# A change to a kernel

A Trainium2 kernel in raw Bass. Each change is traced through the code before it is run; then its result is given, and at the end why.

## The inputs

From the reference program:

~~~python
kernel_name = 'mk_cond_resid_d2_seqx_r8_54fb96'
~~~

The reference program's inputs, by name, type and shape:

~~~text
x: float32 [8, 256, 128]
cond_8: float32 [8, 8]
L0_cond_W_up: float32 [8, 256, 128]
L0_cond_b_up: float32 [8, 256]
L0_cond_W_gate: float32 [8, 256, 128]
L0_cond_b_gate: float32 [8, 256]
L0_cond_W_down: float32 [8, 128, 256]
L0_cond_b_down: float32 [8, 128]
L1_cond_skill_gate: float32 [8, 128, 512]
L1_cond_skill_up: float32 [8, 128, 512]
L1_cond_skill_down: float32 [8, 512, 128]
L1_cond_shared_gate: float32 [128, 512]
L1_cond_shared_up: float32 [128, 512]
L1_cond_shared_down: float32 [512, 128]
~~~

## The kernel

This version passes the check below.

~~~python
from contextlib import ExitStack
import concourse.bass as bass
from concourse import mybir
F32 = mybir.dt.float32
F32R = mybir.dt.float32r
U32 = mybir.dt.uint32
ALU = mybir.AluOpType
ACT = mybir.ActivationFunctionType
AXX = mybir.AxisListType.X
B, S, D = 8, 256, 128
E, TOP_K = 8, 2
H0, H1 = 256, 512
P = 128
C0, C1 = H0 // P, H1 // P
SCALE = 1.0 / 12
UP0, GATE0, DOWN0 = 0, H0, 2 * H0
BUP0 = DOWN0 + C0 * D
BGATE0 = BUP0 + C0
BDOWN0 = BGATE0 + C0
W0 = BUP0
R0 = BDOWN0 + 1
GATE1, UP1, DOWN1 = 0, H1, 2 * H1
W1 = DOWN1 + C1 * D
W0_PIECES = ((0, DOWN0), (DOWN0, W0))
W1_PIECES = ((0, DOWN1), (DOWN1, W1))
MLPS = TOP_K + 1
HALF = 2
STEPS = MLPS * C1 // HALF
H_RING = 3
PS_RING = 2
LAG = 2
AHEAD = 2
assert STEPS % H_RING == 0 and STEPS % PS_RING == 0
UP_AT, TANH_AT, SIGMOID_AT, SILU_AT, PRODUCT_AT, ROUND_AT, REST_AT, DOWN_AT = 1, 2, 2, 3, 4, 5, 5, 5
RESIDUAL_AT, X_HI_AT, X_LO_AT = 0, 1, 2
BIAS_AT = 1
ROUNDS_AT = {0: ("w0", 0), 1: (0, 0), 2: ("w0", 1), 3: (1, 0), 4: (0, 1), 5: (1, 1)}
WARM_UP = 28
def program(nc, x_t, cond, w0_packed, w1_packed, shared_packed, out_t):
    ctx = ExitStack()
    with ctx:
        def sb(name, shape, dt=F32):
            return ctx.enter_context(nc.sbuf_tensor(name, shape, dt))
        def ps(name):
            return ctx.enter_context(nc.psum_tensor(name, [P, 512], F32))
        def sem(name):
            return ctx.enter_context(nc.semaphore(name))
        cond_sb = sb("cond_sb", [P, B, E])
        top_v = sb("top_v", [P, B, E])
        top_i = sb("top_i", [P, B * E], U32)
        top_d = sb("top_d", [P, B, E])
        top_e = sb("top_e", [P, B, E])
        row_a = sb("row_a", [P, B])
        row_b = sb("row_b", [P, B])
        rw = sb("rw", [P, B, TOP_K])
        rw_n = sb("rw_n", [P, B, TOP_K])
        rw_t = sb("rw_t", [P, B, TOP_K])
        mix = sb("mix", [P, B * TOP_K])
        x = sb("x", [P, B * S])
        x_hi = sb("x_hi", [P, B * S], F32R)
        x_lo = sb("x_lo", [P, B * S], F32R)
        x1 = sb("x1", [P, B * S])
        x1_hi = sb("x1_hi", [P, B * S], F32R)
        x1_lo = sb("x1_lo", [P, B * S], F32R)
        w0_raw = [sb(f"w0_raw{j}", [P, R0]) for j in range(2)]
        w0_hi = [sb(f"w0_hi{j}", [P, W0], F32R) for j in range(2)]
        w0_lo = [sb(f"w0_lo{j}", [P, W0], F32R) for j in range(2)]
        bias0 = [sb(f"bias0_{j}", [P, R0 - BUP0]) for j in range(2)]
        half_bup0 = [sb(f"half_bup0_{j}", [P, C0]) for j in range(2)]
        w1_raw = [sb(f"w1_raw{k}", [P, W1]) for k in range(MLPS)]
        w1_hi = [sb(f"w1_hi{k}", [P, W1], F32R) for k in range(MLPS)]
        w1_lo = [sb(f"w1_lo{k}", [P, W1], F32R) for k in range(MLPS)]
        tanh0 = sb("tanh0", [P, C0 * S])
        sigmoid0 = sb("sigmoid0", [P, C0 * S])
        silu0 = [sb(f"silu0_{j}", [P, C0 * S]) for j in range(2)]
        h0 = [sb(f"h0_{j}", [P, C0 * S]) for j in range(2)]
        h0_hi = sb("h0_hi", [P, C0 * S], F32R)
        h0_lo = sb("h0_lo", [P, C0 * S], F32R)
        gelu_h = [sb(f"gelu_h1_{r}", [P, HALF * S]) for r in range(H_RING)]
        h = [sb(f"h1_{r}", [P, HALF * S]) for r in range(H_RING)]
        h_hi = [sb(f"h1_hi{r}", [P, HALF * S], F32R) for r in range(H_RING)]
        h_lo = [sb(f"h1_lo{r}", [P, HALF * S], F32R) for r in range(H_RING)]
        zeros_w = sb("zeros_w", [P, P], F32R)
        zeros_m = sb("zeros_m", [P, 512], F32R)
        table_in = sb("table_in", [P, 1])
        table_out = sb("table_out", [P, 2])
        gate1_ps = [ps(f"gate1_ps{r}") for r in range(PS_RING)]
        up1_ps = [ps(f"up1_ps{r}") for r in range(PS_RING)]
        out1_ps = ps("out1_ps")
        up0_ps, gate0_ps, out0_ps = ps("up0_ps"), ps("gate0_ps"), ps("out0_ps")
        def slot0(b):
            return int(isinstance(b, int) and b == 1)
        def loads0(b):
            return 1 if isinstance(b, int) and b < 2 else b
        def banks0(b):
            return (gate1_ps[1], up1_ps[1]) if slot0(b) else (up0_ps, gate0_ps)
        x_loaded = [sem(f"x_loaded{n}") for n in range(2)]
        w0_loaded = [sem(f"w0_loaded{j}") for j in range(2)]
        w1_loaded = [sem(f"w1_loaded{k}") for k in range(MLPS)]
        routed = sem("routed")
        route_step = sem("route_step")
        top_d_done = sem("top_d_done")
        top_e_done = sem("top_e_done")
        zeroed = sem("zeroed")
        x_hi_done = sem("x_hi_done")
        x_lo_first = sem("x_lo_first")
        x_lo_done = sem("x_lo_done")
        w0_hi_done = sem("w0_hi_done")
        w0_lo_first = sem("w0_lo_first")
        w0_lo_done = sem("w0_lo_done")
        bias0_ready = sem("bias0_ready")
        up0_ready = sem("up0_ready")
        gate0_ready = sem("gate0_ready")
        silu0_first = sem("silu0_first")
        tanh0_done = sem("tanh0_done")
        silu0_step = sem("silu0_step")
        h0_done = sem("h0_done")
        h0_hi_done = sem("h0_hi_done")
        h0_lo_done = sem("h0_lo_done")
        out0_ready = sem("out0_ready")
        x1_done = sem("x1_done")
        x1_hi_done = sem("x1_hi_done")
        x1_lo_done = sem("x1_lo_done")
        w1_hi_done = sem("w1_hi_done")
        w1_split = [[sem(f"w1_{what}_split{k}") for what in ("gate_up", "down")] for k in range(MLPS)]
        gate1_ready = sem("gate1_ready")
        up1_ready = sem("up1_ready")
        gelu_done = sem("gelu_done")
        h_done = sem("h_done")
        h_hi_done = sem("h_hi_done")
        h_lo_done = sem("h_lo_done")
        down_done = sem("down_done")
        y_done = sem("y_done")
        stored = sem("stored")
        cond_loaded = sem("cond_loaded")
        def row(t, b):
            return t[:, bass.ds(b * S, S)]
        def chunk(t, c):
            return t[:, c * S:(c + 1) * S]
        block = ctx.enter_context(nc.Block())
        @block.sync
        def _(sp):
            sp.dma_start(cond_sb[:, :, :].rearrange("p b e -> p (b e)"),
                         cond.partition_broadcast(P)).then_inc(cond_loaded, 16)
            def load0(b):
                sp.wait_ge(routed, b + 1)
                if b >= AHEAD:
                    if b == AHEAD:
                        sp.wait_ge(w0_lo_first, AHEAD + 1)
                        sp.wait_ge(bias0_ready, 2)
                    else:
                        sp.wait_ge(w0_lo_done, 2 * (b - AHEAD))
                        sp.wait_ge(bias0_ready, 2 * b)
                expert = sp.value_load(top_i[0:1, b * E:b * E + 1], min_val=0, max_val=E - 1)
                sp.dma_start(w0_raw[slot0(b)][:, :],
                             w0_packed[bass.ds(expert, 1), :, :].rearrange("e p n -> (e p) n")
                             ).then_inc(w0_loaded[slot0(b)], 16)
            def load1(b, k):
                sp.wait_ge(routed, b + 1)
                if b:
                    sp.wait_ge(w1_split[k][1], b)
                expert = sp.value_load(top_i[0:1, b * E + k:b * E + k + 1], min_val=0, max_val=E - 1)
                sp.dma_start(w1_raw[k][:, :],
                             w1_packed[bass.ds(expert, 1), :, :].rearrange("e p n -> (e p) n")
                             ).then_inc(w1_loaded[k], 16)
            def store(b):
                sp.wait_ge(y_done, b + 1)
                sp.dma_start(out_t[:, b * S:(b + 1) * S], row(x, b)).then_inc(stored, 16)
            for b in range(AHEAD):
                load0(b)
            for k in range(TOP_K):
                load1(0, k)
            sp.dma_start(x[:, AHEAD * S:B * S], x_t[:, AHEAD * S:B * S]).then_inc(x_loaded[1], 16)
            load0(AHEAD)
            sp.dma_start(w1_raw[TOP_K][:, :], shared_packed).then_inc(w1_loaded[TOP_K], 16)
            load1(1, 0)
            for b in range(B):
                if b + 1 < B:
                    load1(b + 1, 1)
                if b:
                    store(b - 1)
                if b + AHEAD + 1 < B:
                    load0(b + AHEAD + 1)
                if b + 2 < B:
                    load1(b + 2, 0)
            store(B - 1)
            sp.wait_ge(stored, 16 * B)
        @block.gpsimd
        def _(pool):
            def rest_w0(n, pieces):
                lo, hi = W0_PIECES[n]
                pool.wait_ge(w0_hi_done, pieces)
                nc.gpsimd.tensor_tensor(w0_lo[0][:, lo:hi], w0_raw[0][:, lo:hi], w0_hi[0][:, lo:hi].bitcast(F32),
                                        ALU.subtract).then_inc(w0_lo_done, 1)
            def rest_w1(k, n, pieces):
                lo, hi = W1_PIECES[n]
                pool.wait_ge(w1_hi_done, pieces)
                nc.gpsimd.tensor_tensor(w1_lo[k][:, lo:hi], w1_raw[k][:, lo:hi], w1_hi[k][:, lo:hi].bitcast(F32),
                                        ALU.subtract).then_inc(w1_split[k][n], 1)
            def rest_x(b):
                pool.wait_ge(x_hi_done, b - AHEAD + 2)
                nc.gpsimd.tensor_tensor(row(x_lo, b), row(x, b), row(x_hi, b).bitcast(F32),
                                        ALU.subtract).then_inc(x_lo_done, 1)
            def layer1(b, first=0, with0=True, with1=True):
                pieces1 = (b * TOP_K + MLPS) * 2
                for s in range(first, STEPS):
                    k, n = ROUNDS_AT[s]
                    if k == "w0" and with0:
                        rest_w0(n, (b + AHEAD) * 2 + n + 1)
                    elif k != "w0" and with1:
                        rest_w1(k, n, pieces1 + TOP_K * n + k + 1)
                    if first and 0 < s < B - AHEAD:
                        rest_x(AHEAD + s)
            for k in range(TOP_K):
                for n in range(2):
                    rest_w1(k, n, 2 * k + n + 1)
            rest_w1(TOP_K, 0, 2 * TOP_K + 1)
            rest_w0(0, AHEAD * 2 + 1)
            rest_x(AHEAD)
            rest_w1(TOP_K, 1, 2 * TOP_K + 2)
            layer1(0, first=1)
            with pool.Fori(1, B - AHEAD) as b:
                layer1(b)
            for b in range(B - AHEAD, B - 1):
                layer1(b, with0=False)
        @block.scalar
        def _(act):
            act.dma_start(x[:, 0:AHEAD * S], x_t[:, 0:AHEAD * S]).then_inc(x_loaded[0], 16)
            act.wait_ge(x_loaded[0], 16)
            nc.scalar.copy(x_hi[:, 0:AHEAD * S], x[:, 0:AHEAD * S]).then_inc(x_hi_done, 1)
            act.wait_ge(top_d_done, 1)
            nc.scalar.activation(top_e[:, :, :], top_d[:, :, :], ACT.Exp).then_inc(top_e_done, 1)
            act.wait_ge(zeroed, 1)
            nc.scalar.activation(table_out[:, 0:1], table_in[:, :], ACT.Silu)
            def round_x(b):
                if b == AHEAD:
                    act.wait_ge(x_loaded[1], 16)
                nc.scalar.copy(row(x_hi, b), row(x, b)).then_inc(x_hi_done, 1)
            def round_w0(b, n):
                j, (lo, hi) = slot0(b), W0_PIECES[n]
                if n == 0:
                    act.wait_ge(w0_loaded[j], loads0(b) * 16)
                if not isinstance(b, int) or b >= AHEAD:
                    act.wait_ge((gate0_ready, out0_ready)[n], b)
                nc.scalar.copy(w0_hi[j][:, lo:hi], w0_raw[j][:, lo:hi]).then_inc(w0_hi_done, 1)
            def round_w1(b, k, n, first=False):
                lo, hi = W1_PIECES[n]
                if n == 0:
                    act.wait_ge(w1_loaded[k], b * 16 + 16)
                if not first:
                    act.wait_ge((up1_ready, down_done)[n], (b - 1) * STEPS + 2 * (k + 1))
                nc.scalar.copy(w1_hi[k][:, lo:hi], w1_raw[k][:, lo:hi]).then_inc(w1_hi_done, 1)
            def silu(b):
                j, (up_ps, _) = slot0(b), banks0(b)
                act.wait_ge(bias0_ready, (b + 1) * 2)
                act.wait_ge(up0_ready, b + 1)
                for c in range(C0):
                    nc.scalar.activation(chunk(silu0[j], c), chunk(up_ps, c), ACT.Silu,
                                         bias=bias0[j][:, c:c + 1]).then_inc(silu0_first, 1)
            def half_tanh(b):
                j, (up_ps, _) = slot0(b), banks0(b)
                act.wait_ge(bias0_ready, (b + 1) * 2)
                act.wait_ge(up0_ready, b + 1)
                for c in range(C0):
                    ins = nc.scalar.activation(chunk(tanh0, c), chunk(up_ps, c), ACT.Tanh,
                                               bias=half_bup0[j][:, c:c + 1], scale=0.5)
                ins.then_inc(tanh0_done, 1)
            def round_h0(b):
                act.wait_ge(h0_done, (b + 1) * C0)
                act.wait_ge(out0_ready, b)
                nc.scalar.copy(h0_hi[:, :], h0[0][:, :]).then_inc(h0_hi_done, C0)
            def round_h0_first(b):
                if b:
                    act.wait_ge(out0_ready, b)
                for c in range(C0):
                    act.wait_ge(h0_done, b * C0 + c + 1)
                    nc.scalar.copy(chunk(h0_hi, c), chunk(h0[slot0(b)], c)).then_inc(h0_hi_done, 1)
            def gelu(n, s):
                act.wait_ge(gate1_ready, n + 1)
                nc.scalar.activation(gelu_h[s % H_RING][:, :], gate1_ps[s % PS_RING][:, :],
                                     ACT.Gelu_apprx_tanh).then_inc(gelu_done, 1)
            def round_h(n, s):
                act.wait_ge(h_done, n + 1)
                nc.scalar.copy(h_hi[s % H_RING][:, :], h[s % H_RING][:, :]).then_inc(h_hi_done, 1)
            def layer1(b, first=0, with0=True, last=False):
                for s in range(STEPS):
                    if s + 1 < STEPS or not last:
                        gelu(b * STEPS + s + 1, (s + 1) % STEPS)
                    round_h(b * STEPS + s, s)
                    if s == ROUND_AT and with0:
                        round_h0(b + AHEAD)
                    k, n = ROUNDS_AT[s]
                    if s < first:
                        pass
                    elif k == "w0" and with0:
                        round_w0(b + AHEAD, n)
                    elif k != "w0" and not last:
                        round_w1(b + 1, k, n)
                    if s == TANH_AT and with0:
                        half_tanh(b + AHEAD)
                    if first and 0 < s < B - AHEAD:
                        round_x(AHEAD + s)
            for n in range(2):
                for b in range(AHEAD):
                    round_w0(b, n)
            silu(0)
            round_h0_first(0)
            round_w1(0, 0, 0, first=True)
            silu(1)
            round_w1(0, 0, 1, first=True)
            round_h0_first(1)
            round_w1(0, 1, 0, first=True)
            nc.scalar.activation(table_out[:, 1:2], table_in[:, :], ACT.Gelu_apprx_tanh)
            round_w1(0, 1, 1, first=True)
            gelu(0, 0)
            round_w1(0, TOP_K, 0, first=True)
            round_w0(AHEAD, 0)
            round_x(AHEAD)
            round_w1(0, TOP_K, 1, first=True)
            layer1(0, first=1)
            with act.Fori(1, B - AHEAD) as b:
                layer1(b)
            for b in range(B - AHEAD, B):
                layer1(b, with0=False, last=b == B - 1)
        @block.vector
        def _(dve):
            nc.vector.memset(table_in[:, :], 0.0)
            nc.vector.memset(zeros_w[:, :].bitcast(F32), 0.0)
            nc.vector.memset(zeros_m[:, :].bitcast(F32), 0.0).then_inc(zeroed, 1)
            dve.wait_ge(cond_loaded, 16)
            steps = [0]
            def step(ins):
                ins.then_inc(route_step, 1)
                steps[0] += 1
                dve.wait_ge(route_step, steps[0])
            for b in range(B):
                step(nc.vector.max(top_v[:, b, :], cond_sb[:, b, :]))
                nc.vector.max_index(top_i[:, b * E:(b + 1) * E], top_v[:, b, :], cond_sb[:, b, :]).then_inc(routed, 1)
            nc.vector.tensor_tensor(top_d[:, :, :], top_v[:, :, :], top_v[:, :, 0:1].to_broadcast([P, B, E]),
                                    ALU.subtract).then_inc(top_d_done, 1)
            dve.wait_ge(x_hi_done, 1)
            nc.vector.tensor_tensor(x_lo[:, 0:AHEAD * S], x[:, 0:AHEAD * S], x_hi[:, 0:AHEAD * S].bitcast(F32),
                                    ALU.subtract).then_inc(x_lo_first, 1)
            def weigh():
                dve.wait_ge(top_e_done, 1)
                step(nc.vector.reduce_sum(row_a[:, :], top_e[:, :, :], AXX))
                step(nc.vector.reciprocal(row_b[:, :], row_a[:, :]))
                step(nc.vector.tensor_tensor(rw[:, :, :], top_e[:, :, 0:TOP_K],
                                             row_b[:, :].unsqueeze(2).to_broadcast([P, B, TOP_K]), ALU.mult))
                step(nc.vector.reduce_sum(row_a[:, :], rw[:, :, :], AXX))
                step(nc.vector.reciprocal(row_b[:, :], row_a[:, :]))
                step(nc.vector.tensor_tensor(rw_n[:, :, :], rw[:, :, :],
                                             row_b[:, :].unsqueeze(2).to_broadcast([P, B, TOP_K]), ALU.mult))
                step(nc.vector.tensor_scalar(rw_t[:, :, :], rw_n[:, :, :], 1.0 - SCALE, None, ALU.mult))
                step(nc.vector.scalar_tensor_tensor(mix[:, :].rearrange("p (b k) -> p b k", k=TOP_K), rw_n[:, :, :],
                                                    SCALE, rw_t[:, :, :], ALU.mult, ALU.add))
            def rest_w0(b, n):
                lo, hi = W0_PIECES[n]
                dve.wait_ge(w0_hi_done, AHEAD * n + b + 1)
                nc.vector.tensor_tensor(w0_lo[b][:, lo:hi], w0_raw[b][:, lo:hi],
                                        w0_hi[b][:, lo:hi].bitcast(F32), ALU.subtract).then_inc(w0_lo_first, 1)
            def copy_bias(b):
                j = slot0(b)
                dve.wait_ge(w0_loaded[j], loads0(b) * 16)
                nc.vector.tensor_copy(bias0[j][:, :], w0_raw[j][:, BUP0:R0]).then_inc(bias0_ready, 1)
                nc.vector.tensor_scalar(half_bup0[j][:, :], w0_raw[j][:, BUP0:BUP0 + C0], 0.5, None,
                                        ALU.mult).then_inc(bias0_ready, 1)
            def sigmoid(b):
                dve.wait_ge(tanh0_done, b - AHEAD + 1)
                nc.vector.tensor_scalar(sigmoid0[:, :], tanh0[:, :], 0.5, 0.5, ALU.mult, ALU.add
                                        ).then_inc(silu0_step, 1)
            def silu(b):
                j, (up_ps, _) = slot0(b), banks0(b)
                dve.wait_ge(silu0_step, (b - AHEAD) * 2 + 1)
                for c in range(C0):
                    ins = nc.vector.scalar_tensor_tensor(chunk(silu0[0], c), chunk(up_ps, c), bias0[j][:, c:c + 1],
                                                         chunk(sigmoid0, c), ALU.add, ALU.mult)
                ins.then_inc(silu0_step, 1)
            def product0(b):
                j, (_, gate_ps) = slot0(b), banks0(b)
                dve.wait_ge(gate0_ready, b + 1)
                for c in range(C0):
                    if isinstance(b, int) and b < AHEAD:
                        dve.wait_ge(silu0_first, b * C0 + c + 1)
                    elif c == 0:
                        dve.wait_ge(silu0_step, (b - AHEAD) * 2 + 2)
                    nc.vector.scalar_tensor_tensor(chunk(h0[slot0(b)], c), chunk(gate_ps, c),
                                                   bias0[j][:, C0 + c:C0 + c + 1],
                                                   chunk(silu0[j], c), ALU.add, ALU.mult).then_inc(h0_done, 1)
            def rest_h0(b):
                dve.wait_ge(h0_hi_done, (b + 1) * C0)
                nc.vector.tensor_tensor(h0_lo[:, :], h0[0][:, :], h0_hi[:, :].bitcast(F32),
                                        ALU.subtract).then_inc(h0_lo_done, C0)
            def rest_h0_first(b):
                for c in range(C0):
                    dve.wait_ge(h0_hi_done, b * C0 + c + 1)
                    nc.vector.tensor_tensor(chunk(h0_lo, c), chunk(h0[slot0(b)], c), chunk(h0_hi, c).bitcast(F32),
                                            ALU.subtract).then_inc(h0_lo_done, 1)
            def residual0(b):
                dve.wait_ge(out0_ready, b + 1)
                nc.vector.scalar_tensor_tensor(row(x1, b), out0_ps[:, 0:S], bias0[slot0(b)][:, 2 * C0:2 * C0 + 1],
                                               row(x, b), ALU.add, ALU.add).then_inc(x1_done, 1)
            def round_x1(b):
                dve.wait_ge(x1_done, b + 1)
                nc.vector.tensor_copy(row(x1_hi, b), row(x1, b)).then_inc(x1_hi_done, 1)
            def rest_x1(b):
                dve.wait_ge(x1_hi_done, b + 1)
                nc.vector.tensor_tensor(row(x1_lo, b), row(x1, b), row(x1_hi, b).bitcast(F32),
                                        ALU.subtract).then_inc(x1_lo_done, 1)
            def product(n, b, s):
                r, k = s % H_RING, s * HALF // C1
                dve.wait_ge(up1_ready, n + 1)
                dve.wait_ge(gelu_done, n + 1)
                if k < TOP_K:
                    ins = nc.vector.scalar_tensor_tensor(h[r][:, :], gelu_h[r][:, :],
                                                         mix[:, bass.ds(b * TOP_K + k, 1)],
                                                         up1_ps[s % PS_RING][:, :], ALU.mult, ALU.mult)
                else:
                    ins = nc.vector.tensor_tensor(h[r][:, :], gelu_h[r][:, :], up1_ps[s % PS_RING][:, :], ALU.mult)
                ins.then_inc(h_done, 1)
            def rest_h(n, r):
                dve.wait_ge(h_hi_done, n + 1)
                nc.vector.tensor_tensor(h_lo[r][:, :], h[r][:, :], h_hi[r][:, :].bitcast(F32),
                                        ALU.subtract).then_inc(h_lo_done, 1)
            def residual1(b):
                dve.wait_ge(down_done, (b + 1) * STEPS)
                nc.vector.tensor_tensor(row(x, b), out1_ps[:, 0:S], row(x1, b), ALU.add).then_inc(y_done, 1)
            def layer1(b, first=False, residual=True, with0=True, last=False):
                for s in range(STEPS):
                    if s < STEPS - 1:
                        product(b * STEPS + s + 1, b, s + 1)
                    elif not last:
                        product((b + 1) * STEPS, b + 1, 0)
                    rest_h(b * STEPS + s, s % H_RING)
                    if s == 0 and not first:
                        residual1(b - 1)
                    if residual:
                        if s == RESIDUAL_AT:
                            residual0(b + 1)
                        if s == X_HI_AT:
                            round_x1(b + 1)
                        if s == X_LO_AT:
                            rest_x1(b + 1)
                    if with0:
                        if s == BIAS_AT:
                            copy_bias(b + AHEAD)
                        if s == SIGMOID_AT:
                            sigmoid(b + AHEAD)
                        if s == SILU_AT:
                            silu(b + AHEAD)
                        if s == PRODUCT_AT:
                            product0(b + AHEAD)
                        if s == REST_AT:
                            rest_h0(b + AHEAD)
            rest_w0(0, 0)
            copy_bias(0)
            rest_w0(1, 0)
            copy_bias(1)
            for b in range(AHEAD):
                rest_w0(b, 1)
            product0(0)
            rest_h0_first(0)
            product0(1)
            residual0(0)
            round_x1(0)
            rest_x1(0)
            rest_h0_first(1)
            weigh()
            product(0, 0, 0)
            layer1(0, first=True)
            with dve.Fori(1, B - AHEAD) as b:
                layer1(b)
            layer1(B - 2, with0=False)
            layer1(B - 1, residual=False, with0=False, last=True)
            residual1(B - 1)
        @block.tensor
        def _(pe):
            def product3(out, w_hi, w_lo, m_hi, m_lo, start, stop):
                nc.tensor.matmul(out, w_hi, m_hi, start=start, stop=False)
                nc.tensor.matmul(out, w_hi, m_lo, start=False, stop=False)
                return nc.tensor.matmul(out, w_lo, m_hi, start=False, stop=stop)
            def wait_w0(b, n):
                if isinstance(b, int) and b < AHEAD:
                    pe.wait_ge(w0_lo_first, AHEAD * n + b + 1)
                else:
                    pe.wait_ge(w0_lo_done, (b - AHEAD) * 2 + n + 1)
            def up0_first():
                pe.wait_ge(x_lo_first, 1)
                pe.wait_ge(w0_hi_done, 1)
                m_hi, m_lo = row(x_hi, 0), row(x_lo, 0)
                for bank, at in zip(banks0(0), (UP0, GATE0)):
                    w_hi = w0_hi[0][:, at:at + P]
                    nc.tensor.matmul(chunk(bank, 0), w_hi, m_hi, start=True, stop=False)
                    nc.tensor.matmul(chunk(bank, 0), w_hi, m_lo, start=False, stop=False)
                wait_w0(0, 0)
                for bank, at, ready in zip(banks0(0), (UP0, GATE0), (up0_ready, gate0_ready)):
                    nc.tensor.matmul(chunk(bank, 0), w0_lo[0][:, at:at + P], m_hi, start=False, stop=True)
                    for c in range(1, C0):
                        cols = slice(at + c * P, at + (c + 1) * P)
                        last = product3(chunk(bank, c), w0_hi[0][:, cols], w0_lo[0][:, cols], m_hi, m_lo, True, True)
                    last.then_inc(ready, 1)
            def up0(b):
                j = slot0(b)
                wait_w0(b, 0)
                for bank, at, ready in zip(banks0(b), (UP0, GATE0), (up0_ready, gate0_ready)):
                    for c in range(C0):
                        cols = slice(at + c * P, at + (c + 1) * P)
                        last = product3(chunk(bank, c), w0_hi[j][:, cols], w0_lo[j][:, cols],
                                        row(x_hi, b), row(x_lo, b), True, True)
                    last.then_inc(ready, 1)
            def down0(b):
                j = slot0(b)
                wait_w0(b, 1)
                for c in range(C0):
                    if isinstance(b, int) and b < AHEAD:
                        pe.wait_ge(h0_lo_done, b * C0 + c + 1)
                    elif c == 0:
                        pe.wait_ge(h0_lo_done, (b + 1) * C0)
                    cols = slice(DOWN0 + c * D, DOWN0 + (c + 1) * D)
                    last = product3(out0_ps[:, 0:S], w0_hi[j][:, cols], w0_lo[j][:, cols],
                                    chunk(h0_hi, c), chunk(h0_lo, c), c == 0, c == C0 - 1)
                last.then_inc(out0_ready, 1)
            def up1(n, b, s, first=False):
                k, half = s * HALF // C1, s % (C1 // HALF)
                if s == 0:
                    pe.wait_ge(x1_lo_done, b + 1)
                if half == 0:
                    pe.wait_ge(w1_split[k][0], b + 1 if k < TOP_K else 1)
                if not first:
                    pe.wait_ge(gelu_done, n - PS_RING + 1)
                    pe.wait_ge(h_done, n - PS_RING + 1)
                for bank, at, ready in ((gate1_ps[s % PS_RING], GATE1, gate1_ready),
                                        (up1_ps[s % PS_RING], UP1, up1_ready)):
                    for c in range(HALF):
                        lo = at + (half * HALF + c) * P
                        last = product3(chunk(bank, c), w1_hi[k][:, lo:lo + P], w1_lo[k][:, lo:lo + P],
                                        row(x1_hi, b), row(x1_lo, b), True, True)
                    last.then_inc(ready, 1)
            def down1(n, b, s, first=False):
                r, k, half = s % H_RING, s * HALF // C1, s % (C1 // HALF)
                if s == 0 and not first:
                    pe.wait_ge(y_done, b)
                if half == 0:
                    pe.wait_ge(w1_split[k][1], b + 1 if k < TOP_K else 1)
                pe.wait_ge(h_lo_done, n + 1)
                for c in range(HALF):
                    lo = DOWN1 + (half * HALF + c) * D
                    last = product3(out1_ps[:, 0:S], w1_hi[k][:, lo:lo + D], w1_lo[k][:, lo:lo + D],
                                    chunk(h_hi[r], c), chunk(h_lo[r], c),
                                    s == 0 and c == 0, s == STEPS - 1 and c == HALF - 1)
                last.then_inc(down_done, 1)
            def layer1(b, first=False, with0=True, last=False):
                for s in range(STEPS):
                    ahead = s + LAG
                    if ahead < STEPS:
                        up1(b * STEPS + ahead, b, ahead)
                    elif not last:
                        up1((b + 1) * STEPS + ahead - STEPS, b + 1, ahead - STEPS)
                    down1(b * STEPS + s, b, s, first)
                    if s == UP_AT and with0:
                        pe.wait_ge(x_lo_done, b + 1)
                        up0(b + AHEAD)
                    if s == DOWN_AT and with0:
                        down0(b + AHEAD)
            pe.wait_ge(zeroed, 1)
            for _ in range(WARM_UP):
                nc.tensor.matmul(out1_ps[:, :], zeros_w[:, :], zeros_m[:, :], start=True, stop=True)
            up0_first()
            up0(1)
            down0(0)
            up1(0, 0, 0, first=True)
            down0(1)
            up1(1, 0, 1, first=True)
            layer1(0, first=True)
            with pe.Fori(1, B - AHEAD) as b:
                layer1(b)
            for b in range(B - AHEAD, B):
                layer1(b, with0=False, last=b == B - 1)
def kernel(x, cond_8, L0_cond_W_up, L0_cond_b_up, L0_cond_W_gate, L0_cond_b_gate, L0_cond_W_down, L0_cond_b_down,
           L1_cond_skill_gate, L1_cond_skill_up, L1_cond_skill_down,
           L1_cond_shared_gate, L1_cond_shared_up, L1_cond_shared_down):
    import numpy as np
    import concourse.bacc as bacc
    from concourse.bass_utils import run_bass_kernel_spmd
    def chunks_to_columns(w, parts):
        *lead, rows, n = w.shape
        w = w.reshape(*lead, parts, rows // parts, n)
        return np.moveaxis(w, -3, -2).reshape(*lead, rows // parts, parts * n)
    x_t = np.ascontiguousarray(np.asarray(x).reshape(B * S, D).T)
    cond = np.ascontiguousarray(np.asarray(cond_8).reshape(B * E))
    w0 = np.concatenate([
        np.swapaxes(np.asarray(L0_cond_W_up), 1, 2),
        np.swapaxes(np.asarray(L0_cond_W_gate), 1, 2),
        chunks_to_columns(np.swapaxes(np.asarray(L0_cond_W_down), 1, 2), C0),
        chunks_to_columns(np.asarray(L0_cond_b_up)[:, :, None], C0),
        chunks_to_columns(np.asarray(L0_cond_b_gate)[:, :, None], C0),
        np.asarray(L0_cond_b_down)[:, :, None],
    ], axis=-1)
    w1 = np.concatenate([np.asarray(L1_cond_skill_gate), np.asarray(L1_cond_skill_up),
                         chunks_to_columns(np.asarray(L1_cond_skill_down), C1)], axis=-1)
    shared = np.concatenate([np.asarray(L1_cond_shared_gate), np.asarray(L1_cond_shared_up),
                             chunks_to_columns(np.asarray(L1_cond_shared_down), C1)], axis=-1)
    arrays = {"x_t": x_t, "cond": cond, "w0": w0, "w1": w1, "shared": shared}
    arrays = {name: np.ascontiguousarray(a) for name, a in arrays.items()}
    nc = bacc.Bacc("TRN2", target_bir_lowering=False, num_devices=1)
    ins = [nc.dram_tensor(name, a.shape, mybir.dt.from_np(a.dtype), kind="ExternalInput").ap()
           for name, a in arrays.items()]
    out = nc.dram_tensor("out_t", (D, B * S), F32, kind="ExternalOutput").ap()
    program(nc, *ins, out)
    got = run_bass_kernel_spmd(nc, [arrays], core_ids=[0]).results[0]["out_t"]
    return np.ascontiguousarray(got.T).reshape(B, S, D)
~~~

## The check

Each version is built for the chip and then run in the instruction-level simulator with its race detector on. The run must end, and the outputs must be finite and agree with the reference within bounds. A version can fail by a data race, a semaphore race, a deadlock, NaN or inf, wrong values, a read of memory that it has not written, or a refusal by the build. The simulator fills memory that was never written with NaN and refuses most reads of bytes that still belong to an earlier tile.

## Change 1, to the kernel above

~~~diff
--- before.py
+++ after.py
@@ -19,12 +19,13 @@
 BDOWN0 = BGATE0 + C0
 W0 = BUP0
 R0 = BDOWN0 + 1
-GATE1, UP1, DOWN1 = 0, H1, 2 * H1
+HALF = 2
+DOWN1 = 2 * H1
 W1 = DOWN1 + C1 * D
 W0_PIECES = ((0, DOWN0), (DOWN0, W0))
 W1_PIECES = ((0, DOWN1), (DOWN1, W1))
+SHARED_PIECES = ((0, DOWN1 // 2), (DOWN1 // 2, DOWN1), (DOWN1, W1))
 MLPS = TOP_K + 1
-HALF = 2
 STEPS = MLPS * C1 // HALF
 H_RING = 3
 PS_RING = 2
@@ -34,8 +35,10 @@
 UP_AT, TANH_AT, SIGMOID_AT, SILU_AT, PRODUCT_AT, ROUND_AT, REST_AT, DOWN_AT = 1, 2, 2, 3, 4, 5, 5, 5
 RESIDUAL_AT, X_HI_AT, X_LO_AT = 0, 1, 2
 BIAS_AT = 1
-ROUNDS_AT = {0: ("w0", 0), 1: (0, 0), 2: ("w0", 1), 3: (1, 0), 4: (0, 1), 5: (1, 1)}
-WARM_UP = 28
+W0_AT = {0: 0, 2: 1}
+W1_AT = {0: (2, 1, 0), 3: (1, 0, 1), 4: (2, 0, 1), 5: (1, 1, 1)}
+EARLY_X = AHEAD + 1
+WARM_UP = 18
 def program(nc, x_t, cond, w0_packed, w1_packed, shared_packed, out_t):
     ctx = ExitStack()
     with ctx:
@@ -96,6 +99,7 @@
             return (gate1_ps[1], up1_ps[1]) if slot0(b) else (up0_ps, gate0_ps)
         x_loaded = [sem(f"x_loaded{n}") for n in range(2)]
         w0_loaded = [sem(f"w0_loaded{j}") for j in range(2)]
+        shared_loaded = [sem(f"shared_loaded{n}") for n in range(len(SHARED_PIECES))]
         w1_loaded = [sem(f"w1_loaded{k}") for k in range(MLPS)]
         routed = sem("routed")
         route_step = sem("route_step")
@@ -121,6 +125,7 @@
         x1_done = sem("x1_done")
         x1_hi_done = sem("x1_hi_done")
         x1_lo_done = sem("x1_lo_done")
+        shared_hi_done = sem("shared_hi_done")
         w1_hi_done = sem("w1_hi_done")
         w1_split = [[sem(f"w1_{what}_split{k}") for what in ("gate_up", "down")] for k in range(MLPS)]
         gate1_ready = sem("gate1_ready")
@@ -142,6 +147,11 @@
         def _(sp):
             sp.dma_start(cond_sb[:, :, :].rearrange("p b e -> p (b e)"),
                          cond.partition_broadcast(P)).then_inc(cond_loaded, 16)
+            def load_shared(n):
+                lo, hi = SHARED_PIECES[n]
+                sp.dma_start(w1_raw[0][:, lo:hi], shared_packed[:, lo:hi]).then_inc(shared_loaded[n], 16)
+            for n in range(2):
+                load_shared(n)
             def load0(b):
                 sp.wait_ge(routed, b + 1)
                 if b >= AHEAD:
@@ -159,7 +169,7 @@
                 sp.wait_ge(routed, b + 1)
                 if b:
                     sp.wait_ge(w1_split[k][1], b)
-                expert = sp.value_load(top_i[0:1, b * E + k:b * E + k + 1], min_val=0, max_val=E - 1)
+                expert = sp.value_load(top_i[0:1, b * E + k - 1:b * E + k], min_val=0, max_val=E - 1)
                 sp.dma_start(w1_raw[k][:, :],
                              w1_packed[bass.ds(expert, 1), :, :].rearrange("e p n -> (e p) n")
                              ).then_inc(w1_loaded[k], 16)
@@ -168,21 +178,19 @@
                 sp.dma_start(out_t[:, b * S:(b + 1) * S], row(x, b)).then_inc(stored, 16)
             for b in range(AHEAD):
                 load0(b)
-            for k in range(TOP_K):
-                load1(0, k)
-            sp.dma_start(x[:, AHEAD * S:B * S], x_t[:, AHEAD * S:B * S]).then_inc(x_loaded[1], 16)
+            load_shared(2)
+            load1(0, 1)
             load0(AHEAD)
-            sp.dma_start(w1_raw[TOP_K][:, :], shared_packed).then_inc(w1_loaded[TOP_K], 16)
-            load1(1, 0)
+            load1(0, 2)
+            sp.dma_start(x[:, EARLY_X * S:B * S], x_t[:, EARLY_X * S:B * S]).then_inc(x_loaded[1], 16)
             for b in range(B):
+                if b:
+                    store(b - 1)
                 if b + 1 < B:
                     load1(b + 1, 1)
-                if b:
-                    store(b - 1)
+                    load1(b + 1, 2)
                 if b + AHEAD + 1 < B:
                     load0(b + AHEAD + 1)
-                if b + 2 < B:
-                    load1(b + 2, 0)
             store(B - 1)
             sp.wait_ge(stored, 16 * B)
         @block.gpsimd
@@ -192,48 +200,54 @@
                 pool.wait_ge(w0_hi_done, pieces)
                 nc.gpsimd.tensor_tensor(w0_lo[0][:, lo:hi], w0_raw[0][:, lo:hi], w0_hi[0][:, lo:hi].bitcast(F32),
                                         ALU.subtract).then_inc(w0_lo_done, 1)
+            def rest_shared(n):
+                lo, hi = SHARED_PIECES[n]
+                pool.wait_ge(shared_hi_done, n + 1)
+                nc.gpsimd.tensor_tensor(w1_lo[0][:, lo:hi], w1_raw[0][:, lo:hi], w1_hi[0][:, lo:hi].bitcast(F32),
+                                        ALU.subtract).then_inc(w1_split[0][n // 2], 1)
             def rest_w1(k, n, pieces):
                 lo, hi = W1_PIECES[n]
                 pool.wait_ge(w1_hi_done, pieces)
                 nc.gpsimd.tensor_tensor(w1_lo[k][:, lo:hi], w1_raw[k][:, lo:hi], w1_hi[k][:, lo:hi].bitcast(F32),
                                         ALU.subtract).then_inc(w1_split[k][n], 1)
             def rest_x(b):
-                pool.wait_ge(x_hi_done, b - AHEAD + 2)
+                pool.wait_ge(x_hi_done, b - EARLY_X + 2)
                 nc.gpsimd.tensor_tensor(row(x_lo, b), row(x, b), row(x_hi, b).bitcast(F32),
                                         ALU.subtract).then_inc(x_lo_done, 1)
-            def layer1(b, first=0, with0=True, with1=True):
-                pieces1 = (b * TOP_K + MLPS) * 2
-                for s in range(first, STEPS):
-                    k, n = ROUNDS_AT[s]
-                    if k == "w0" and with0:
-                        rest_w0(n, (b + AHEAD) * 2 + n + 1)
-                    elif k != "w0" and with1:
-                        rest_w1(k, n, pieces1 + TOP_K * n + k + 1)
-                    if first and 0 < s < B - AHEAD:
-                        rest_x(AHEAD + s)
-            for k in range(TOP_K):
-                for n in range(2):
-                    rest_w1(k, n, 2 * k + n + 1)
-            rest_w1(TOP_K, 0, 2 * TOP_K + 1)
+            def layer1(b, first=False, with0=True, last=False):
+                pieces = b * len(W1_AT) + len(W1_AT)
+                for s in range(STEPS):
+                    if s in W1_AT:
+                        k, n, ahead = W1_AT[s]
+                        if not ahead or not last:
+                            rest_w1(k, n, pieces + sorted(W1_AT).index(s))
+                    if s in W0_AT and with0 and not (first and s == 0):
+                        rest_w0(W0_AT[s], (b + AHEAD) * 2 + W0_AT[s] + 1)
+                    if first and s < B - EARLY_X:
+                        rest_x(EARLY_X + s)
+            for n in range(2):
+                rest_shared(n)
+            rest_shared(2)
+            rest_w1(1, 0, 1)
             rest_w0(0, AHEAD * 2 + 1)
-            rest_x(AHEAD)
-            rest_w1(TOP_K, 1, 2 * TOP_K + 2)
-            layer1(0, first=1)
+            rest_w1(1, 1, 2)
+            rest_w1(2, 0, 3)
+            layer1(0, first=True)
             with pool.Fori(1, B - AHEAD) as b:
                 layer1(b)
-            for b in range(B - AHEAD, B - 1):
-                layer1(b, with0=False)
+            for b in range(B - AHEAD, B):
+                layer1(b, with0=False, last=b == B - 1)
         @block.scalar
         def _(act):
-            act.dma_start(x[:, 0:AHEAD * S], x_t[:, 0:AHEAD * S]).then_inc(x_loaded[0], 16)
+            act.dma_start(x[:, 0:EARLY_X * S], x_t[:, 0:EARLY_X * S]).then_inc(x_loaded[0], 16)
             act.wait_ge(x_loaded[0], 16)
-            nc.scalar.copy(x_hi[:, 0:AHEAD * S], x[:, 0:AHEAD * S]).then_inc(x_hi_done, 1)
+            nc.scalar.copy(x_hi[:, 0:EARLY_X * S], x[:, 0:EARLY_X * S]).then_inc(x_hi_done, 1)
             act.wait_ge(top_d_done, 1)
             nc.scalar.activation(top_e[:, :, :], top_d[:, :, :], ACT.Exp).then_inc(top_e_done, 1)
             act.wait_ge(zeroed, 1)
             nc.scalar.activation(table_out[:, 0:1], table_in[:, :], ACT.Silu)
             def round_x(b):
-                if b == AHEAD:
+                if b == EARLY_X:
                     act.wait_ge(x_loaded[1], 16)
                 nc.scalar.copy(row(x_hi, b), row(x, b)).then_inc(x_hi_done, 1)
             def round_w0(b, n):
@@ -282,42 +296,37 @@
             def round_h(n, s):
                 act.wait_ge(h_done, n + 1)
                 nc.scalar.copy(h_hi[s % H_RING][:, :], h[s % H_RING][:, :]).then_inc(h_hi_done, 1)
-            def layer1(b, first=0, with0=True, last=False):
+            def layer1(b, first=False, with0=True, last=False):
                 for s in range(STEPS):
                     if s + 1 < STEPS or not last:
                         gelu(b * STEPS + s + 1, (s + 1) % STEPS)
                     round_h(b * STEPS + s, s)
                     if s == ROUND_AT and with0:
                         round_h0(b + AHEAD)
-                    k, n = ROUNDS_AT[s]
-                    if s < first:
-                        pass
-                    elif k == "w0" and with0:
-                        round_w0(b + AHEAD, n)
-                    elif k != "w0" and not last:
-                        round_w1(b + 1, k, n)
+                    if s in W1_AT:
+                        k, n, ahead = W1_AT[s]
+                        if not ahead or not last:
+                            round_w1(b + ahead, k, n, first=b + ahead == 0 if first else False)
+                    if s in W0_AT and with0 and not (first and s == 0):
+                        round_w0(b + AHEAD, W0_AT[s])
                     if s == TANH_AT and with0:
                         half_tanh(b + AHEAD)
-                    if first and 0 < s < B - AHEAD:
-                        round_x(AHEAD + s)
+                    if first and s < B - EARLY_X:
+                        round_x(EARLY_X + s)
             for n in range(2):
                 for b in range(AHEAD):
                     round_w0(b, n)
             silu(0)
             round_h0_first(0)
-            round_w1(0, 0, 0, first=True)
             silu(1)
-            round_w1(0, 0, 1, first=True)
-            round_h0_first(1)
             round_w1(0, 1, 0, first=True)
             nc.scalar.activation(table_out[:, 1:2], table_in[:, :], ACT.Gelu_apprx_tanh)
+            gelu(0, 0)
+            round_h0_first(1)
+            round_w0(AHEAD, 0)
             round_w1(0, 1, 1, first=True)
-            gelu(0, 0)
-            round_w1(0, TOP_K, 0, first=True)
-            round_w0(AHEAD, 0)
-            round_x(AHEAD)
-            round_w1(0, TOP_K, 1, first=True)
-            layer1(0, first=1)
+            round_w1(0, 2, 0, first=True)
+            layer1(0, first=True)
             with act.Fori(1, B - AHEAD) as b:
                 layer1(b)
             for b in range(B - AHEAD, B):
@@ -339,8 +348,12 @@
             nc.vector.tensor_tensor(top_d[:, :, :], top_v[:, :, :], top_v[:, :, 0:1].to_broadcast([P, B, E]),
                                     ALU.subtract).then_inc(top_d_done, 1)
             dve.wait_ge(x_hi_done, 1)
-            nc.vector.tensor_tensor(x_lo[:, 0:AHEAD * S], x[:, 0:AHEAD * S], x_hi[:, 0:AHEAD * S].bitcast(F32),
+            nc.vector.tensor_tensor(x_lo[:, 0:EARLY_X * S], x[:, 0:EARLY_X * S], x_hi[:, 0:EARLY_X * S].bitcast(F32),
                                     ALU.subtract).then_inc(x_lo_first, 1)
+            def round_shared(n):
+                lo, hi = SHARED_PIECES[n]
+                dve.wait_ge(shared_loaded[n], 16)
+                nc.vector.tensor_copy(w1_hi[0][:, lo:hi], w1_raw[0][:, lo:hi]).then_inc(shared_hi_done, 1)
             def weigh():
                 dve.wait_ge(top_e_done, 1)
                 step(nc.vector.reduce_sum(row_a[:, :], top_e[:, :, :], AXX))
@@ -411,9 +424,9 @@
                 r, k = s % H_RING, s * HALF // C1
                 dve.wait_ge(up1_ready, n + 1)
                 dve.wait_ge(gelu_done, n + 1)
-                if k < TOP_K:
+                if k:
                     ins = nc.vector.scalar_tensor_tensor(h[r][:, :], gelu_h[r][:, :],
-                                                         mix[:, bass.ds(b * TOP_K + k, 1)],
+                                                         mix[:, bass.ds(b * TOP_K + k - 1, 1)],
                                                          up1_ps[s % PS_RING][:, :], ALU.mult, ALU.mult)
                 else:
                     ins = nc.vector.tensor_tensor(h[r][:, :], gelu_h[r][:, :], up1_ps[s % PS_RING][:, :], ALU.mult)
@@ -427,6 +440,8 @@
                 nc.vector.tensor_tensor(row(x, b), out1_ps[:, 0:S], row(x1, b), ALU.add).then_inc(y_done, 1)
             def layer1(b, first=False, residual=True, with0=True, last=False):
                 for s in range(STEPS):
+                    if first and s == 1:
+                        weigh()
                     if s < STEPS - 1:
                         product(b * STEPS + s + 1, b, s + 1)
                     elif not last:
@@ -452,6 +467,8 @@
                             product0(b + AHEAD)
                         if s == REST_AT:
                             rest_h0(b + AHEAD)
+            for n in range(2):
+                round_shared(n)
             rest_w0(0, 0)
             copy_bias(0)
             rest_w0(1, 0)
@@ -460,13 +477,13 @@
                 rest_w0(b, 1)
             product0(0)
             rest_h0_first(0)
-            product0(1)
+            round_shared(2)
             residual0(0)
             round_x1(0)
             rest_x1(0)
+            product0(1)
+            product(0, 0, 0)
             rest_h0_first(1)
-            weigh()
-            product(0, 0, 0)
             layer1(0, first=True)
             with dve.Fori(1, B - AHEAD) as b:
                 layer1(b)
@@ -524,15 +541,18 @@
                 k, half = s * HALF // C1, s % (C1 // HALF)
                 if s == 0:
                     pe.wait_ge(x1_lo_done, b + 1)
-                if half == 0:
-                    pe.wait_ge(w1_split[k][0], b + 1 if k < TOP_K else 1)
+                if k == 0:
+                    pe.wait_ge(w1_split[0][0], half + 1)
+                elif half == 0:
+                    pe.wait_ge(w1_split[k][0], b + 1)
                 if not first:
                     pe.wait_ge(gelu_done, n - PS_RING + 1)
                     pe.wait_ge(h_done, n - PS_RING + 1)
-                for bank, at, ready in ((gate1_ps[s % PS_RING], GATE1, gate1_ready),
-                                        (up1_ps[s % PS_RING], UP1, up1_ready)):
+                gate = half * 2 * HALF * P
+                for bank, at, ready in ((gate1_ps[s % PS_RING], gate, gate1_ready),
+                                        (up1_ps[s % PS_RING], gate + HALF * P, up1_ready)):
                     for c in range(HALF):
-                        lo = at + (half * HALF + c) * P
+                        lo = at + c * P
                         last = product3(chunk(bank, c), w1_hi[k][:, lo:lo + P], w1_lo[k][:, lo:lo + P],
                                         row(x1_hi, b), row(x1_lo, b), True, True)
                     last.then_inc(ready, 1)
@@ -541,7 +561,7 @@
                 if s == 0 and not first:
                     pe.wait_ge(y_done, b)
                 if half == 0:
-                    pe.wait_ge(w1_split[k][1], b + 1 if k < TOP_K else 1)
+                    pe.wait_ge(w1_split[k][1], b + 1 if k else 1)
                 pe.wait_ge(h_lo_done, n + 1)
                 for c in range(HALF):
                     lo = DOWN1 + (half * HALF + c) * D
@@ -558,7 +578,8 @@
                         up1((b + 1) * STEPS + ahead - STEPS, b + 1, ahead - STEPS)
                     down1(b * STEPS + s, b, s, first)
                     if s == UP_AT and with0:
-                        pe.wait_ge(x_lo_done, b + 1)
+                        if not first:
+                            pe.wait_ge(x_lo_done, b)
                         up0(b + AHEAD)
                     if s == DOWN_AT and with0:
                         down0(b + AHEAD)
@@ -569,8 +590,8 @@
             up0(1)
             down0(0)
             up1(0, 0, 0, first=True)
+            up1(1, 0, 1, first=True)
             down0(1)
-            up1(1, 0, 1, first=True)
             layer1(0, first=True)
             with pe.Fori(1, B - AHEAD) as b:
                 layer1(b)
@@ -596,10 +617,12 @@
         chunks_to_columns(np.asarray(L0_cond_b_gate)[:, :, None], C0),
         np.asarray(L0_cond_b_down)[:, :, None],
     ], axis=-1)
-    w1 = np.concatenate([np.asarray(L1_cond_skill_gate), np.asarray(L1_cond_skill_up),
-                         chunks_to_columns(np.asarray(L1_cond_skill_down), C1)], axis=-1)
-    shared = np.concatenate([np.asarray(L1_cond_shared_gate), np.asarray(L1_cond_shared_up),
-                             chunks_to_columns(np.asarray(L1_cond_shared_down), C1)], axis=-1)
+    def pack1(gate, up, down):
+        gate, up, down, half = np.asarray(gate), np.asarray(up), np.asarray(down), HALF * P
+        return np.concatenate([part[..., at:at + half] for at in range(0, H1, half) for part in (gate, up)]
+                              + [chunks_to_columns(down, C1)], axis=-1)
+    w1 = pack1(L1_cond_skill_gate, L1_cond_skill_up, L1_cond_skill_down)
+    shared = pack1(L1_cond_shared_gate, L1_cond_shared_up, L1_cond_shared_down)
     arrays = {"x_t": x_t, "cond": cond, "w0": w0, "w1": w1, "shared": shared}
     arrays = {name: np.ascontiguousarray(a) for name, a in arrays.items()}
     nc = bacc.Bacc("TRN2", target_bir_lowering=False, num_devices=1)
~~~

### Trace

1. The hunks in order:
- Constants: shared MLP becomes k=0; `SHARED_PIECES`, `W0_AT`, `W1_AT`, `EARLY_X = 3`, `WARM_UP = 18`.
- Semaphores: `shared_loaded[0..2]` and `shared_hi_done` are added.
- SP: shared weights load into `w1_raw[0]` in three pieces, experts use k=1,2 with top_i column k-1, and the load order changes.
- Pool: `rest_shared`, new `layer1`, new `w1_hi_done` counts, and x_lo from row 3.
- ACT: three x rows are rounded at once, `layer1` follows the new schedule, and in the prologue `gelu(0, 0)` precedes `round_h0_first(1)`.
- DVE: `round_shared` is added, `weigh` moves into layer1(0) at s=1, and `product0(1)` goes after `rest_x1(0)`.
- PE: new waits on `w1_split`, interleaved gate/up columns, an x_lo wait lowered by one, and `up1(1, 0, 1, first=True)` moved ahead of `down0(1)`.
- Host: `pack1` interleaves gate and up halves.

2. Column layout. `pack1` gives gate[0:256], up[0:256], gate[256:512], up[256:512], then down. `gate = half * 2 * HALF * P` gives 0 or 512, and up starts at 256 or 768. Both match. Shared pieces are (0,512), (512,1024), (1024,1536), so half 0 needs piece 0 and half 1 needs piece 1. `pe.wait_ge(w1_split[0][0], half + 1)` asks for 1 and 2, and `n // 2` yields increments 0,0,1 over the two semaphores. The down piece takes `w1_split[0][1]` to 1, as down1 asks.

3. Does the count of `w1_hi_done` agree between ACT and Pool? ACT prologue: (1,0)→1, (1,1)→2, (2,0)→3. Layer b then adds (2,1), (1,0), (2,0), (1,1) at s = 0,3,4,5. Pool's `pieces` = 4b+4, so b=0 waits 4,5,6,7, b=1 waits 8..11, and b=7 waits 32 only. ACT gives 3+4·7+1=32. These agree.

4. Reuse of w1_hi. For k=1, n=0 of b+1, ACT waits up1_ready ≥ 6b+4, which covers steps 2 and 3. For k=2, n=0 the value is 6b+6. For k=1, n=1 it is down_done ≥ 6b+4. For k=2, n=1 inside layer b, the wait is down_done ≥ 6(b-1)+6 = 6b, the end of the previous layer. PE waits `w1_split[k][1]` ≥ b+1 before the new down at step 4. SP reloads `w1_raw[k]` for b only after `w1_split[k][1]` ≥ b, the last piece subtracted. Since the (k,0) piece is subtracted earlier on Pool and a different Q7 core serves only its own partitions, completion of piece 0 needs thought: the semaphore gates completion of the later instruction, and each core finishes its own share of the first before the second. That closes it.

5. Rows of x. Rows 0..2 are under `x_lo_first`, which PE waits for in `up0_first`. up0(2) in layer1(0) therefore needs no more. Row 3 raises x_lo_done to 1, and layer1(1) waits b=1 for up0(3). At b=5 it waits 5 for row 7. Pool's wait x_hi_done ≥ b-3+2 is 2 for row 3, ACT's second increment. Closed.

6. Start-up for a cycle. DVE's `product(0, 0, 0)` now stands before `rest_h0_first(1)`. It needs up1_ready ≥ 1 and gelu_done ≥ 1. PE issues up1(0) before `down0(1)`, and ACT issues `gelu(0, 0)` before `round_h0_first(1)`. ACT's preceding `round_w1(0, 1, 0)` needs SP's load1(0,1), which waits only routed ≥ 1. DVE's round_shared(2) needs load_shared(2), issued after two load0 calls that wait routed 1 and 2. No loop is formed. `weigh` runs before product for step 2, the first use of `mix`.

7. out0_ps: down0(1) overwrites it with start at c=0. It first waits h0_lo_done ≥ 3, raised by `rest_h0_first(1)`, and DVE's residual0(0) is before that with x1_done waited by round_x1(0). Ordered.

8. The PSUM banks around the moved up1. `banks0(b)` for b=1 returns `(gate1_ps[1], up1_ps[1])`, so up0(1) puts layer-0 up sums in gate1_ps[1] and gate sums in up1_ps[1]. Readers are ACT's `silu(1)` and DVE's `product0(1)`. up1(1,0,1) has s % PS_RING = 1 and writes those same two banks with start=True. Which wait keeps it behind the readers?

9. In the earlier order, `down0(1)` stood first and waited h0_lo_done ≥ 3, then 4. Those increments come after h0_done 3 and 4, hence after product0(1) and silu(1) of both chunks. That wait was a guard.

10. In the new order, PE runs up1(0,0,0), then up1(1,0,1). Waits for the first: x1_lo_done ≥ 1 and w1_split[0][0] ≥ 1. Waits for the second: s≠0 so no x1 wait; `w1_split[0][0]` ≥ 2; `if not first` skips gelu_done and h_done. Earlier, down0(0) waited h0_lo_done 1 and 2, for b=0 only.

11. Could x1_lo_done ≥ 1 imply the reads transitively? DVE order is `residual0(0)`, `round_x1(0)`, `rest_x1(0)`, then `product0(1)`. The increment comes from rest_x1(0), before product0(1) even begins. w1_split[0][0] ≥ 2 depends on shared_hi_done ≥ 2, from the start of DVE's list. On ACT, silu(1) follows round_h0_first(0), whose completion is all that h0_lo_done 2 proves. Neither reader is covered.

12. So PE matmuls into gate1_ps[1] are unordered with the ScalarE read of silu(1), and those into up1_ps[1] are unordered with the VectorE read of product0(1), the latter issued just about when PE gets x1_lo_done. The Trainium skill's PSUM page says that a TensorE write and another engine's read of one bank and quadrant need a semaphore between them, and that the hardware does not arbitrate. The fault stands on every schedule as a missing edge, and the overwrite can also spoil h0 of batch 1.

13. Remaining place: up1(2) waits gelu_done ≥ 1 and h_done ≥ 1 for ring slot 0. It is guarded and says nothing about slot 1.

14. Ranking: the one fault found is the unordered reuse of gate1_ps[1] and up1_ps[1] in the prologue. Counts and start-up waits otherwise balance, so no hang comes ahead of it. The forecast is a data race report on those banks.

Verdict before the run: it fails with a data race (chance of passing: 4 in 100).

### Result

The version failed with a data race.

~~~text
PsumBankConflict: PSUM bank conflict (core 0): PE WRITE(gate1_ps1) and the earlier Activation READ(gate1_ps1) both use PSUM bank 1, partitions 0-31, and nothing orders them: the earlier instruction is Activation instruction #14 and engine PE is only synchronized with Activation instructions through #12.
Prior Instruction I-569 : ACT Activation out=[dt.float32@silu0_1_set+256:[[512, 128], [1, 256]]] in=[dt.float32@gate1_ps1_set+256:[[512, 128], [1, 256]], dt.float32@bias0_1_set+1:[[5, 128], [1, 1]], 1, 0] func=ActivationFunctionType.Silu  update:S[silu0_first]++1
Current Instruction I-1193 :  PE Matmult wait:S[w1_gate_up_split0]>=2 out=[dt.float32@gate1_ps1_set:[[512, 128], [1, 256]]] in=[dt.float32r@x1_hi_set:[[2048, 128], [1, 256]], dt.float32r@w1_hi0_set+512:[[1536, 128], [1, 128]]] start_tensor_calc=True stop_tensor_calc=False tile_size=(128, 128) tile_position=(0, 0) 
~~~

## Trying a fix

Step 12 found this: I-1193 is the first matmul of `up1(1, 0, 1, first=True)`, and I-569 is the second chunk of `silu(1)`, reading `gate1_ps1`. PE knows Activation through #12; the read is #14. A wait must cover `silu(1)` and `product0(1)`.

~~~diff
--- before.py
+++ after.py
@@ -591,4 +591,5 @@
             down0(0)
             up1(0, 0, 0, first=True)
+            pe.wait_ge(h0_done, AHEAD * C0)
             up1(1, 0, 1, first=True)
             down0(1)
~~~

The fourth `h0_done` increment completes `product0(1)`, which waited for both chunks of `silu(1)`, so both banks' readers precede the matmuls. The DVE reaches `product0(1)` without needing `up1(1)` or `down0(1)`, so no cycle forms, and later increments come from the same engine in order. The moved order stays. The remaining risk is another prologue fault hidden behind this one; the recounted semaphores and reuse waits balance. Chance of passing: 90 in 100.

The patched version passed the check.

The pass confirms that the one added wait removes the reported conflict and that no second fault stops this check; the patched version was not run on a chip. The patch cures the fault and keeps `up1(1, 0, 1, first=True)` ahead of `down0(1)`. It gives up the overlap of that call with `product0(1)`: its gate matmuls now wait for `product0(1)` too, though their bank needs only `silu(1)`.

## Why change 1 failed

The deciding rule is in the message and on the Trainium skill's PSUM page: two engines on one bank and quadrant need ordering, since the hardware does not arbitrate. Before the change the `x1_lo_done` wait in `up1(0, 0, 0, first=True)` already gave that order to both lent banks, since `product0(1)` then stood before `rest_x1(0)`; the `h0_lo_done` waits in `down0(1)` gave it again. A run on a chip could end in a collision error, wrong reads or overwritten sums; it was not run there.

The trace in hindsight. The forecast was right. Steps 8, 10 and 11 decided it, and they hold. The message confirms the `gate1_ps[1]` half. The other half, `up1_ps[1]` against `product0(1)`, was not reported; in the patched version `h0_done` >= 4 orders both. That version's pass supports the count and start-up checks of steps 3 to 6 in the simulator.

To carry over. When a call is moved ahead of another call on the same engine, list the waits in the call it passes and check that each earlier access by another engine to the PSUM banks and quadrants it writes is still ordered before it.
